# A change to a kernel

A Trainium2 kernel in raw Bass. Each change is traced through the code before it is run; then its result is given, and at the end why.

## The inputs

From the reference program:

~~~python
kernel_name = 'mk_flamingo_gated_d4_seqx_r8_de5c3e'
~~~

The reference program's inputs, by name, type and shape:

~~~text
x: float32 [32, 64, 256]
ctx_2048: float32 [32, 64, 256]
mask_BxSxS2_ff0: float32 [32, 64, 64]
g_xattn: float32 [4]
g_ffn: float32 [4]
L0_xattn_w: float32 [256]
L0_xattn_u: float32 [256]
L0_ffn_Wg: float32 [704, 256]
L0_ffn_Wu: float32 [704, 256]
L0_ffn_Wd: float32 [256, 704]
L0_ffn_Wr: float32 [8, 256]
L0_ffn_Ag: float32 [8, 16, 256]
L0_ffn_Bg: float32 [8, 704, 16]
L0_ffn_Au: float32 [8, 16, 256]
L0_ffn_Bu: float32 [8, 704, 16]
L0_ffn_Ad: float32 [8, 16, 704]
L0_ffn_Bd: float32 [8, 256, 16]
L1_ffn_w_gate_up: float32 [2048, 256]
L1_ffn_w_proj: float32 [256, 1024]
L2_xattn_wq: float32 [256, 256]
L2_xattn_bq: float32 [256]
L2_xattn_wk: float32 [256, 256]
L2_xattn_bk: float32 [256]
L2_xattn_wv: float32 [256, 256]
L2_xattn_bv: float32 [256]
L2_xattn_wo: float32 [256, 256]
L2_xattn_bo: float32 [256]
L2_ffn_gate_w: float32 [1024, 256]
L2_ffn_gate_b: float32 [1024]
L2_ffn_val_w: float32 [1024, 256]
L2_ffn_val_b: float32 [1024]
L2_ffn_out_w: float32 [256, 1024]
L2_ffn_out_b: float32 [256]
L3_xattn_Wq: float32 [64, 64]
L3_xattn_bq: float32 [64]
L3_xattn_Wk: float32 [64, 64]
L3_xattn_bk: float32 [64]
L3_xattn_Wv: float32 [64, 64]
L3_xattn_bv: float32 [64]
L3_xattn_Wo: float32 [64, 64]
L3_xattn_bo: float32 [64]
L3_ffn_W1: float32 [1024, 256]
L3_ffn_W2: float32 [256, 1024]
L3_ffn_W3: float32 [1024, 256]
~~~

## The kernel

This version passes the check below. Parts that the changes do not touch are left out, as marked.

~~~python
import concourse.bass as bass
from concourse import mybir
from contextlib import ExitStack
F32 = mybir.dt.float32
BF16 = mybir.dt.bfloat16
F16 = mybir.dt.float16
I32 = mybir.dt.int32
ACT = mybir.ActivationFunctionType
ALU = mybir.AluOpType
AX = mybir.AxisListType.X
P = 128
BATCH, SEQ, DIM = 32, 64, 256
TOK = BATCH * SEQ
TILES = TOK // P
BT = 4
# ... lines 16 to 29 left out
H3, D3 = 8, 8
class Chain:
# ... lines 32 to 37 left out
    def enter(self, i, links):
        self.loop, self.before = (i, links), self.n
# ... lines 40 to 43 left out
def flamingo_kernel(nc, a, out, phases):
    ctx = ExitStack()
    with ctx:
# ... lines 47 to 51 left out
        bank = [banks[:, i, :] for i in range(8)]
# ... lines 53 to 58 left out
        ones = sb("ones", [P, P])
# ... lines 60 to 294 left out
        def moe_tensor(pe, ph):
            def gate_up(b, m, v):
                m0, ms = MC0[m]
                g, u = bank[2 * (m % 2)], bank[2 * (m % 2) + 1]
                if v == 0:
                    for dst, w in ((g, wgT), (u, wuT)):
                        for c in range(KC):
                            ins = nc.tensor.matmul(dst[0:ms, :], w[:, c, m0:m0 + ms], moe_xT[:, c, :],
                                                   start=c == 0, stop=c == KC - 1, skip_group_check=True)
                else:
                    for dst, w, k in ((g, bgT, v - 1), (u, buT, v + 1)):
                        ins = nc.tensor.matmul(dst[0:ms, :], w[:, m0:m0 + ms], zz[:, k, :],
                                               start=False, stop=True, skip_group_check=True)
                ins.then_inc(moe_gu, 1)
            def down(m):
                m0, ms = MC0[m]
                for t in range(BT):
                    nc.tensor.matmul(bank[4 + t // 2][:, (t % 2) * DIM:(t % 2 + 1) * DIM],
                                     hb[0:ms, 0, m % 2, t * P:(t + 1) * P], wdT[0:ms, m, :],
                                     start=m == 0 and t % 2 == 0, stop=False, skip_group_check=True)
# ... lines 315 to 319 left out
            with pe.Fori(0, BLOCKS) as b:
# ... lines 321 to 333 left out
                for k, w in enumerate((agT, auT)):
# ... lines 335 to 359 left out
                for t in range(BT):
                    ins = nc.tensor.matmul(bank[4 + t // 2][:, (t % 2) * DIM:(t % 2 + 1) * DIM],
                                           dd[:, 0, t * P:(t + 1) * P], bdT,
                                           start=False, stop=True, skip_group_check=True)
# ... lines 364 to 391 left out
        def moe_vector(dve, link, ph):
            def wide(v):
                return v.unsqueeze(2).broadcast_to([P, BT, E0])
# ... lines 395 to 402 left out
            with dve.Fori(0, BLOCKS) as b:
                link.enter(b, MOE_LINKS + LN_LINKS)
# ... lines 405 to 410 left out
                nc.vector.tensor_tensor(pr, lg, wide(rt[:, 0, :]), ALU.subtract).then_inc(shifted, 1)
# ... lines 412 to 415 left out
                d8 = down8.unsqueeze(1).broadcast_to([P, BT, E0])
# ... lines 417 to 428 left out
                nc.vector.tensor_copy(
                    hot_wide.rearrange("p k t (e r) -> p (k t) e r", e=E0),
                    hot.rearrange("p k t e -> p (k t) e").unsqueeze(3).broadcast_to([P, 4 * BT, E0, R0])
# ... lines 432 to 436 left out
                link(nc.vector.tensor_tensor(mm[:, 1, :], mm[:, 1, :], mm[:, 0, :], ALU.subtract))
# ... lines 438 to 468 left out
        def conv_tensor(pe, ph):
            pe.wait_ge(ctx_in, 16)
            pe.wait_ge(pad_ready, 1)
            with pe.Fori(0, BLOCKS) as b:
# ... lines 473 to 479 left out
                for tap in range(TILES - 1, -1, -1):
                    l0 = PAD - 2 - 2 * tap
                    for g in range(G1):
                        rows = slice(SEQ * (g % 2), SEQ * (g % 2) + SEQ)
                        o = bank[4 + g // 2][rows, :].rearrange("p (b l) -> p b l", b=BB)[:, :, l0:SEQ]
                        ins = nc.tensor.matmul(o, ctx_nat[:, tap, g * SEQ:(g + 1) * SEQ],
                                               xg[:, g, :, l0 + 1 + 2 * tap:SEQ + 1 + 2 * tap],
                                               start=tap == TILES - 1, stop=tap == 0)
# ... lines 488 to 505 left out
        def conv_vector(dve, link, ph):
            link(nc.vector.memset(xg[:, :, :, 0:PAD], 0.0))
            nc.vector.memset(xg[SEQ:P, :, :, W1 - 1:W1], 0.0).then_inc(pad_ready, 1)
            with dve.Fori(0, BLOCKS) as b:
                link.enter(b, LN_LINKS)
                dve.wait_ge(xn_ready, BLOCKS * ph + b + 1)
                nc.vector.tensor_copy(
                    xn_twice.rearrange("p t g (w i) -> p (t g) w i", w=2),
                    xn[:, :, :].rearrange("p t (g i) -> p (t g) i", g=G1).unsqueeze(2).broadcast_to([P, BT * G1, 2, SEQ])
# ... lines 515 to 548 left out
        def ternary_abs(pool, link):
# ... lines 550 to 557 left out
            pool.nop().then_inc(abs_ready, 1)
# ... lines 559 to 572 left out
        def ternary_quantise(pool, link):
            pool.wait_ge(mean_ready, PARTS1 // 512)
            link(nc.gpsimd.tensor_scalar(w_mean, w_mean, 1e-8, None, ALU.max))
            for n, dst in enumerate((wgu[:, 0, :], wgu[:, 1, :], wpr[:, :, :].rearrange("p m n -> p (m n)"))):
# ... lines 577 to 579 left out
                link(nc.gpsimd.tensor_tensor(w_wide, w, w_wide, ALU.subtract))
                link(nc.gpsimd.tensor_scalar(w_flag, w_wide, 0.0, None, ALU.is_gt))
                link(nc.gpsimd.tensor_tensor(w_tmp, w_flag, s, ALU.mult))
                link(nc.gpsimd.tensor_tensor(w_tmp, w_tmp, w, ALU.subtract))
# ... lines 584 to 587 left out
            pool.nop().then_inc(tern_ready, 1)
# ... lines 589 to 605 left out
        def ternary_tensor(pe, ph):
            pe.wait_ge(tern_ready, 1)
            def gate_up(b, m):
                if m >= 2:
                    pe.wait_ge(t_h, MC * b + m - 1)
                for half in range(2):
                    for c in range(KC):
                        for n, xs in enumerate((x_hi, x_lo)):
# ... lines 614 to 617 left out
            def down(b, m):
                pe.wait_ge(t_sq, MC * b + m + 1)
                for t in range(BT):
                    nc.tensor.matmul(bank[4 + t // 2][:, (t % 2) * DIM:(t % 2 + 1) * DIM],
                                     h1[:, m % 4, t * P:(t + 1) * P], wpr[:, m, :],
                                     start=m == 0 and t % 2 == 0, stop=m == MC - 1, skip_group_check=True)
                for t in range(BT):
                    ins = nc.tensor.matmul(bank[6][:, t:t + 1], h1s[:, m % 4, t * P:(t + 1) * P], ones[:, 0:1],
                                           start=m == 0 and t == 0, stop=m == MC - 1, skip_group_check=True)
# ... lines 627 to 656 left out
        def ternary_vector(dve, link, ph):
            with dve.Fori(0, BLOCKS) as b:
                link.enter(b, 20 + LN_LINKS)
                dve.wait_ge(t_hi, b + 1)
                for c in range(KC):
                    ins = nc.vector.tensor_tensor(x_lo[:, c, :], bank[4 + c], x_hi[:, c, :], ALU.subtract)
# ... lines 663 to 696 left out
        def had_butterflies(pool, link):
            pool.wait_ge(had_in, 48)
            src, dst = w2n, w2b
            step = 1
            while step < FF3:
                def pairs(v):
                    return v.rearrange("p c (n two h) -> p (c n) two h", two=2, h=step)
                for k, op in enumerate((ALU.add, ALU.subtract)):
                    ins = nc.gpsimd.tensor_tensor(pairs(dst)[:, :, k, :], pairs(src)[:, :, 0, :],
                                                  pairs(src)[:, :, 1, :], op)
                    link(ins)
                src, dst = dst, src
                step *= 2
            assert src is w2n
            pool.nop().then_inc(fwht_ready, 1)
# ... lines 712 to 721 left out
        def had_tensor(pe, ph):
# ... lines 723 to 731 left out
            def gate_up(b, m):
                if m >= 2:
                    pe.wait_ge(f_h, MC * b + m - 1)
                for half, w in enumerate((w1T, w3T)):
# ... lines 736 to 739 left out
            def down(b, m):
                pe.wait_ge(f_h, MC * b + m + 1)
                for t in range(BT):
                    ins = nc.tensor.matmul(bank[4 + t // 2][:, (t % 2) * DIM:(t % 2 + 1) * DIM],
                                           h3[:, m % 4, t * P:(t + 1) * P], w2hT[:, m, :],
                                           start=m == 0 and t % 2 == 0, stop=m == MC - 1, skip_group_check=True)
# ... lines 746 to 776 left out
        def had_vector(dve, link, ph):
            with dve.Fori(0, BLOCKS) as b:
                link.enter(b, LN_LINKS)
# ... lines 780 to 792 left out
        hm2, hm3 = consts[:, 0:H2 // 2], consts[:, 8:8 + H3]
# ... lines 794 to 798 left out
        def quantise(link, src, mid, dst, factor, least, top=None):
            link(nc.vector.tensor_reduce(out=amax[:, :], in_=src, axis=AX, op=ALU.max, apply_absolute_value=True))
# ... lines 801 to 805 left out
            for t in range(BT):
                ins = nc.vector.tensor_scalar(mid[:, t, :], src[:, t, :], qr[:, t:t + 1], ROUND, ALU.mult, ALU.add)
# ... lines 808 to 871 left out
        def attn2_sync(sp, ph):
# ... lines 873 to 875 left out
            for dst, n in ((bq_b, "bq2"), (bv_b, "bv2"), (bo_b, "bo2")):
                sp.dma_start(dst, a[n].rearrange("(o n) -> o n", o=1).broadcast_to([P, DIM])).then_inc(a2_in, 16)
# ... lines 878 to 880 left out
            for k, n in enumerate(("wq2", "wo2")):
                sp.dma_start(w_nat[:, k, :, :], a[n].rearrange("(c p) n -> p c n", p=P)).then_inc(a2_in, 16)
        def attn2_ctx(sp, ph):
            src = a["ctx_t"].rearrange("(c p) (b k) -> p c b k", p=P, k=SEQ)
            with sp.Fori(0, BLOCKS) as b:
                sp.wait_ge(x_done, updated(ph, b))
                for c in range(KC):
                    for w in range(2):
                        sp.dma_start(ctd_[:, c, :, w, :], src[:, c, bass.ds(b * BB, BB), :]).then_inc(ctd_in, 16)
# ... lines 890 to 907 left out
        def attn2_prep_tensor(pe, ph):
            pe.wait_ge(x_done, updated(ph, 0))
            pe.wait_ge(w2_int, 1)
            for k in range(2):
# ... lines 912 to 915 left out
                for o in range(KC):
                    ins = nc.tensor.matmul(bank[2 + k][:, o * P:(o + 1) * P], ones[:, :], diag[:, k, o, :],
                                           start=True, stop=True)
            ins.then_inc(w2_done, 1)
        def attn2_prep_scalar(act):
            act.wait_ge(w2_done, 1)
            for k, (dst, scl) in enumerate(((wqT2, sq_b), (woT2, so_b))):
# ... lines 923 to 925 left out
        def attn2_tensor(pe, ph):
            pe.wait_ge(a2_w_ready, 1)
            def turn_ints(src):
                for c in range(KC):
                    for t in range(BT):
                        ins = nc.tensor.transpose(bf_bank(0)[:, c * BTOK + t * P:c * BTOK + (t + 1) * P],
                                                  src[:, t, c * P:(c + 1) * P], ident_h[:, :])
# ... lines 933 to 940 left out
            def values(b, t):
                if t > 0:
                    pe.wait_ge(v2_ready, BT * b + t)
                for k in range(2):
                    for c in range(KC):
                        ins = nc.tensor.matmul(bank[7][:, k * DIM:(k + 1) * DIM],
                                               ctd[:, c, (2 * t + k) * P:(2 * t + k + 1) * P], wvT2[:, c, :],
                                               start=c == 0, stop=c == KC - 1)
                ins.then_inc(v2_done, 1)
            def scores(b, t):
                if t >= 2:
                    pe.wait_ge(sc_read, BT * b + t - 1)
                for hf in range(2):
                    pe.wait_ge(km_ready, 2 * (BT * b + t) + hf + 1)
                    for k in range(2):
                        rows = slice(k * SEQ, (k + 1) * SEQ)
                        ins = nc.tensor.matmul(bank[2 * (t % 2) + hf][rows, :],
# ... lines 958 to 979 left out
            with pe.Fori(0, BLOCKS) as b:
# ... lines 981 to 991 left out
                values(b, 0)
# ... lines 993 to 1000 left out
                for t in range(BT):
                    if t + 1 < BT:
                        scores(b, t + 1)
                        values(b, t + 1)
# ... lines 1005 to 1037 left out
        def attn2_gpsimd(pool, link, ph):
            with pool.Fori(0, BLOCKS) as b:
                pool.wait_ge(k2_ready, b + 1)
                for t in range(BT):
                    for hf in range(2):
                        if t > 0:
                            pool.wait_ge(scored, 2 * (BT * b + t - 1) + hf + 1)
                        for k in range(2):
                            keys = kT2[:, hf, t * P + k * SEQ:t * P + (k + 1) * SEQ]
                            ins = nc.gpsimd.tensor_tensor(km_[:, hf, k, :, :],
                                                          keys.unsqueeze(1).broadcast_to([P, 8, SEQ]),
                                                          hm2.unsqueeze(2).broadcast_to([P, 8, SEQ]), ALU.mult)
                        ins.then_inc(km_ready, 1)
        def attn2_vector(dve, link, ph):
            dve.wait_ge(masks_in, 16)
            def first(b, t):
# ... lines 1054 to 1056 left out
                for k in range(2):
                    for par in range(2):
                        def heads(v):
                            return v.rearrange("p (h w d) -> p h w d", w=2, d=D2)[:, :, par, :]
                        ins = nc.vector.scalar_tensor_tensor(
                            out=heads(vm[:, t % 2, k * DIM:(k + 1) * DIM]), in0=heads(bank[7][:, k * DIM:(k + 1) * DIM]),
                            scalar=half_of[par], in1=heads(bv_b), op0=ALU.mult, op1=ALU.add)
# ... lines 1064 to 1067 left out
                for hf in range(2):
                    s = sc[:, t % 2, 8 * hf:8 * hf + 8, :]
                    ins = nc.vector.scalar_tensor_tensor(
                        out=s, in0=bank[2 * (t % 2) + hf].rearrange("p (h k) -> p h k", h=8), scalar=D2 ** -0.5,
                        in1=mask[:, bass.ds(BT * b + t, 1), :].broadcast_to([P, 8, SEQ]), op0=ALU.mult, op1=ALU.add)
# ... lines 1073 to 1076 left out
                nc.vector.tensor_tensor(s, s, m2[:, 0, :].unsqueeze(2).broadcast_to([P, H2, SEQ]),
                                        ALU.subtract).then_inc(sc_shift, 1)
            def second(b, t):
# ... lines 1080 to 1085 left out
                nc.vector.tensor_tensor(q_mid[:, t, :].rearrange("p (h d) -> p h d", h=H2),
                                        bank[6][:, (t % 2) * DIM:(t % 2 + 1) * DIM].rearrange("p (h d) -> p h d", h=H2),
                                        m2[:, 1, :].unsqueeze(2).broadcast_to([P, H2, D2]), ALU.mult).then_inc(o2_ready, 1)
            with dve.Fori(0, BLOCKS) as b:
                link.enter(b, ATTN2_LINKS + LN_LINKS)
# ... lines 1091 to 1100 left out
                nc.vector.tensor_tensor(q_mid, q_mid, bq_b.unsqueeze(1).broadcast_to([P, BT, DIM]),
# ... lines 1102 to 1117 left out
                link(nc.vector.tensor_tensor(q_mid, q_mid, bo_b.unsqueeze(1).broadcast_to([P, BT, DIM]), ALU.add))
# ... lines 1119 to 1138 left out
        def bit_sync(sp):
            if "ternary" in phases:
                sp.wait_ge(tern_ready, 1)
            for k, (n, c) in enumerate((("gwT2", KC), ("vwT2", KC), ("owT2", MC))):
                sp.dma_start(raw[:, k * 2048:(k + 1) * 2048].rearrange("p (c n) -> p c n", c=c),
                             a[n].rearrange("(c p) n -> p c n", p=P)).then_inc(bit_raw_in, 16)
            for dst, n, w in ((gb_b[:, 0, :], "gb2", FF2), (gb_b[:, 1, :], "vb2", FF2), (ob_b, "ob2", DIM)):
                sp.dma_start(dst, a[n].rearrange("(o n) -> o n", o=1).broadcast_to([P, w])).then_inc(bit_b_in, 16)
# ... lines 1147 to 1155 left out
        def bit_prep_tensor(pe, ph):
            pe.wait_ge(gam_part_ready, 1)
            pe.wait_ge(x_done, updated(ph, 0))
            nc.tensor.matmul(bank[0][:, 0:3], ones[:, :], gam_part[:, :], start=True, stop=True).then_inc(gam_done, 1)
# ... lines 1160 to 1263 left out
        def bit_vector(dve, link, ph):
            dve.wait_ge(bit_b_in, 48)
            def gate_value(b, t):
                for f in range(2):
# ... lines 1268 to 1271 left out
                    for k, (dst, done) in enumerate(((bg, bg_ready), (bv, bv_ready))):
# ... lines 1273 to 1275 left out
            def to_ints(b, t):
                dve.wait_ge(bh_ready, 8 * b + 2 * t + 2)
                h, j = bh[:, t % 2, :], slice(t % 2, t % 2 + 1)
# ... lines 1279 to 1295 left out
            with dve.Fori(0, BLOCKS) as b:
                link.enter(b, BIT_LINKS + LN_LINKS)
# ... lines 1298 to 1314 left out
        C3 = DIM
        PAIRS3 = ((0, 0), (0, 1), (0, 2), (1, 0), (1, 1), (2, 0))
        RUNS3 = ((0, 3, 0), (3, 2, 1), (5, 1, 2))
        MROW = len(PAIRS3) * D3
        SLOT = SEQ + H3
        bd, at = part(late, 5632, [P, 6, P])
        rope, at = part(late, at, [P, 4, C3])
# ... lines 1322 to 1325 left out
        qS, at = part(work, 0, [P, BT, H3, C3], BF16)
        rot3, at = part(work, at, [P, 2, C3])
        ra3, at = part(work, at, [P, C3])
        rb3, at = part(work, at, [P, C3])
        rest3, at = part(work, at, [P, 2, C3])
        parts3, at = part(work, at, [P, 3, 2, C3], BF16)
        pt3, at = part(work, at, [P, 2, 2, 2 * C3])
        mx3, at = part(work, at, [P, 2, 2, H3])
        mm3, at = part(work, at, [P, 2, 2, 2, H3], BF16)
        mT3, at = part(work, at, [4 * H3, C3], BF16)
        rc3, at = part(work, at, [P, 2, 2, H3])
        KS_AT = 9 * 1024
        assert at <= KS_AT, at
        kS, at = part(work, KS_AT, [P, BT, H3, C3], BF16)
        assert at <= 13 * 1024, at
        vv0, at = part(shelf, 0, [P, 2, 2, H3 * (SLOT + D3)])
        oT3, at = part(shelf, at, [P, C3])
        on3, at = part(shelf, at, [P, 2, P])
        assert at <= 3360, at
        vv1, at = part(late, 0, [P, 2, 2, H3 * (SLOT + D3)])
        cs3, at = part(late, at, [P, BT, C3])
        osb3, at = part(late, at, [SLOT, 2 * C3])
        assert at <= 5632, at
        vv3 = (vv0, vv1)
        scratch = nc.dram_tensor("scratch", (3, 2, D3, 2 * H3, C3), BF16, kind="Internal").ap()
        a3_in = sem("a3_in")
        bd_zero = sem("bd_zero")
        vv_clear = sem("vv_clear")
        cs_ready = sem("cs_ready")
        p3_q = sem("p3_q")
        p3_k = sem("p3_k")
        p3_v = sem("p3_v")
        misc_read = sem("misc_read")
        rot_ready = sem("rot_ready")
        parts_ready = sem("parts_ready")
        parts_out = sem("parts_out")
        stack_in = sem("stack_in")
# ... lines 1363 to 1368 left out
        exp3 = sem("exp3")
        pv3_done = sem("pv3_done")
        o_copied = sem("o_copied")
# ... lines 1372 to 1374 left out
        def attn3_sync(sp):
            sp.wait_ge(bd_zero, 1)
            for n in range(6):
                for k in range(2):
                    rows = slice(k * SEQ, (k + 1) * SEQ)
                    sp.dma_start(bd[rows, n, rows], a["w3T"][n, :, :]).then_inc(a3_in, 16)
            for k in range(2):
                sp.dma_start(b3[k * SEQ:(k + 1) * SEQ, :], a["b3"]).then_inc(a3_in, 16)
            sp.dma_start(rope, a["rope"]).then_inc(a3_in, 16)
            for k in range(2):
                sp.dma_start(bv3[:, k * SEQ:(k + 1) * SEQ],
                             a["bv3"].rearrange("(o n) -> o n", o=1).broadcast_to([P, SEQ])).then_inc(a3_in, 16)
        A3_DMAS = 17
        def attn3_consts(pool, link, ph):
            pool.wait_ge(x_done, updated(max(ph - 1, 0), 0))
            nc.gpsimd.memset(bd, 0.0).then_inc(bd_zero, 1)
            nc.gpsimd.memset(kS, 1.0).then_inc(vv_clear, 1)
            clear_values(link, 0).then_inc(vv_clear, 1)
        def clear_values(link, j):
            link(nc.gpsimd.memset(vv3[j], 0.0))
            sums = vv3[j].rearrange("p s k n -> p (s k) n")[:, :, 0:H3 * (SLOT + 1)]
            return nc.gpsimd.memset(sums.rearrange("p n (h c) -> p n h c", h=H3)[:, :, :, SEQ], 1.0)
# ... lines 1397 to 1409 stand in the diff
            def project(m, t, step, used):
                if used is not None:
                    pe.wait_ge(misc_read, used)
                if step == 2:
                    for h in range(2):
                        ins = nc.tensor.matmul(bank[7][:, h * P:(h + 1) * P], cs3[:, t, h * P:(h + 1) * P],
                                               bd[:, 4, :], start=True, stop=True)
                    ins.then_inc(p3_v, 1)
                    return
                src = xn[:, t, :] if step == 0 else ctx_nat[:, m, :]
                for k in range(2):
                    ins = nc.tensor.matmul(bank[7][:, k * C3:(k + 1) * C3], bd[:, 2 * step + k, :], src,
                                           start=True, stop=True)
                ins.then_inc(p3_q if step == 0 else p3_k, 1)
            def largest(m, i, units):
                if units[0] == 0:
                    pe.wait_ge(stack_in, 16 * STACK_DMAS * (m + 1))
                for u in units:
                    k, tc, hp = u % 2, u // 2 % 2, u // 4
                    rows = stack_rows(k, MROW)
                    if u >= 2 or not isinstance(m, int) or m >= 1:
                        pe.wait_ge(mx_read, 16 * m + u - 1)
                    for h in range(2):
                        ins = nc.tensor.matmul(bank[u % 2][:, h * C3:(h + 1) * C3],
                                               qS[rows, i, 2 * hp + h, tc * P:(tc + 1) * P], kS[rows, i, 2 * hp + h, :],
                                               start=True, stop=True)
                    ins.then_inc(s1_done, 1)
            def turn_largest(m, used):
                pe.wait_ge(m_ready, m + 1)
                pe.wait_ge(misc_read, used)
                for tc in range(2):
                    ins = nc.tensor.transpose(bf_bank(7)[0:4 * H3, tc * P:(tc + 1) * P],
                                              mm3[:, tc, :, :, :].rearrange("p k s h -> p (k s h)"), ident_h[:, :])
                ins.then_inc(m_turned, 1)
            def scores(n, i, h):
                if h == 0:
                    pe.wait_ge(mrow_in, 32 * (n + 1))
                if h >= 2:
                    pe.wait_ge(exp3, 8 * n + h - 1)
                for sc_ in range(2):
                    for k in range(2):
                        rows = stack_rows(k, MROW + 2)
                        ins = nc.tensor.matmul(bank[2 + 2 * (h % 2) + k][:, sc_ * C3:(sc_ + 1) * C3],
# ... lines 1453 to 1515 stand in the diff
            pe.wait_ge(ctx_in, 16)
            project(0, 0, 0, None)
            project(0, 0, 1, 1)
            pe.wait_ge(cs_ready, 1)
            project(0, 0, 2, 2)
            project(1, 1, 0, 3)
            project(1, 1, 1, 4)
            largest(0, 0, range(16))
            turn_largest(0, 5)
            for t in range(BT):
                tile_(0, t)
            with pe.Fori(1, BLOCKS - 1) as b:
                for t in range(BT):
# ... lines 1529 to 1535 stand in the diff
                act.wait_ge(m_turned, m + 1)
                if not isinstance(m, int) or m >= 1:
                    act.wait_ge(mrow_in, 32 * m)
                nc.scalar.activation(mT3, bf_bank(7)[0:4 * H3, 0:C3], ACT.Copy).then_inc(misc_read, 1)
            def turned(m):
                act.wait_ge(on_turned, m + 1)
                if not isinstance(m, int) or m >= 1:
                    act.wait_ge(out3_done, m)
                nc.scalar.activation(oT3, bank[7][:, 0:C3], ACT.Copy).then_inc(misc_read, 1)
            def outputs(m):
                act.wait_ge(pv3_done, H3 * m + H3)
                if not isinstance(m, int) or m >= 1:
                    act.wait_ge(o_turned, m)
                nc.scalar.activation(osb3, bank[6][0:SLOT, :], ACT.Copy).then_inc(o_copied, 1)
            def tile_(b, t):
                n = BT * b + t
                for h in range(H3):
# ... lines 1553 to 1563 stand in the diff
            with act.Fori(1, BLOCKS - 1) as b:
                for t in range(BT):
# ... lines 1566 to 1588 stand in the diff
                    sp.dma_start(qS[k * SEQ + MROW:k * SEQ + MROW + 2, i, :, :],
# ... lines 1590 to 1599 stand in the diff
            largest(0, 0, START3)
            for t in range(BT):
                tile_(0, t)
            with sp.Fori(1, BLOCKS - 1) as b:
                for t in range(BT):
                    tile_(b, t)
            for t in range(BT):
# ... lines 1607 to 1631 stand in the diff
            pool.wait_ge(ctx_in, 16)
            contexts(0)
            split(0)
            split(1)
            clear_values(link, 1).then_inc(vv_clear, 1)
# ... lines 1637 to 1643 stand in the diff
            for t in range(BT):
                tile_(BLOCKS - 1, t)
        def attn3_vector(dve, link, ph):
            dve.wait_ge(a3_in, 16 * A3_DMAS)
            dve.wait_ge(vv_clear, 2)
            link(nc.vector.tensor_scalar(bo3g, b3[:, 4:5], gates[:, 3:4], None, ALU.mult))
# ... lines 1650 to 1656 stand in the diff
                                                         in1=rope[:, 2 * step + k, :], op0=ALU.add, op1=ALU.mult)
                link(ins)
                dve.nop().then_inc(misc_read, 1)
                nc.vector.tensor_tensor(rot3[:, step, :], ra3, rb3, ALU.add).then_inc(rot_ready, 1)
                dve.wait_ge(rot_ready, 2 * m + step + 1)
            def values(m, j):
                dve.wait_ge(p3_v, m + 1)
                v = vv3[j].rearrange("p s k (h c) -> p s k h c", h=H3)
                for h in range(2):
                    ins = nc.vector.tensor_tensor(
                        v[:, h, :, :, 0:D3], bank[7][:, h * P:(h + 1) * P].rearrange("p (b h c) -> p b h c", b=2, h=H3),
                        bv3.rearrange("p (b h c) -> p b h c", b=2, h=H3), ALU.add)
                ins.then_inc(misc_read, 1)
            def largest(m, units):
                for u in units:
                    k, tc, hp = u % 2, u // 2 % 2, u // 4
                    dve.wait_ge(s1_done, 16 * m + u + 1)
                    nc.vector.tensor_reduce(out=mx3[:, tc, k, 2 * hp:2 * hp + 2],
                                            in_=bank[u % 2].rearrange("p (h s) -> p h s", h=2), axis=AX,
                                            op=ALU.max).then_inc(mx_read, 1)
            def split_largest(m):
                dve.wait_ge(mx_read, 16 * m + 16)
                if not isinstance(m, int) or m >= 1:
                    dve.wait_ge(m_turned, m)
                link(nc.vector.tensor_scalar(mm3[:, :, :, 0, :], mx3, -1.0, None, ALU.mult))
                nc.vector.scalar_tensor_tensor(out=mm3[:, :, :, 1, :], in0=mx3, scalar=-1.0, in1=mm3[:, :, :, 0, :],
                                               op0=ALU.mult, op1=ALU.subtract).then_inc(m_ready, 1)
                dve.wait_ge(m_ready, m + 1)
            def divide(m):
                dve.wait_ge(o_turned, m + 1)
                if not isinstance(m, int) or m >= 1:
                    dve.wait_ge(on_turned, m)
                o = bank[7][:, 0:4 * SLOT].rearrange("p (k t c) -> p k t c", k=2, t=2)
                link(nc.vector.reciprocal(rc3, o[:, :, :, SEQ:SLOT]))
                for tc in range(2):
                    ins = nc.vector.tensor_tensor(
                        on3[:, tc, :].rearrange("p (b h c) -> p b h c", b=2, h=H3),
                        o[:, :, tc, 0:SEQ].rearrange("p b (h c) -> p b h c", h=H3),
                        rc3[:, :, tc, :].unsqueeze(3).broadcast_to([P, 2, H3, D3]), ALU.mult)
                ins.then_inc(misc_read, 1)
            def update(m, used, done):
                dve.wait_ge(out3_done, m + 1)
                xs = x[:, m, :]
                nc.vector.scalar_tensor_tensor(out=xs, in0=bank[7][:, 0:C3], scalar=gates[:, 3:4], in1=xs,
                                               op0=ALU.mult, op1=ALU.add).then_inc(misc_read, 1)
                dve.wait_ge(misc_read, used + 1)
                ins = nc.vector.tensor_scalar(xs, xs, bo3g[:, 0:1], None, ALU.add)
                if done:
                    ins.then_inc(x_done, 1)
                else:
# ... lines 1707 to 1735 stand in the diff
            rotate(0, 0, p3_q)
            rotate(0, 1, p3_k)
            values(0, 0)
            rotate(1, 0, p3_q)
            rotate(1, 1, p3_k)
            largest(0, range(16))
            split_largest(0)
            for t in range(BT):
                tile_(0, t)
            with dve.Fori(1, BLOCKS - 1) as b:
                link.enter(b - 1, 5 * BT - 1 + LN_LINKS)
                for t in range(BT):
                    tile_(b, t)
            link.leave(BLOCKS - 2)
            for t in range(BT):
                tile_(BLOCKS - 1, t)
            divide(TILES - 1)
            update(TILES - 1, misc_before(TILES, 4), True)
# ... lines 1754 to 1758 left out
        def _(sp):
            sp.dma_start(x[:, :, :], a["x"].rearrange("(t p) d -> p t d", p=P)).then_inc(x_in, 16)
            sp.dma_start(consts[:, :], a["consts"]).then_inc(consts_in, 16)
            for i, n in enumerate(("g_xattn", "g_ffn")):
                g = a[n].rearrange("(o n) -> o n", o=1).broadcast_to([P, 4])
# ... lines 1764 to 1791 left out
        def _(pe):
            pe.wait_ge(consts_ready, 1)
            for ph, name in enumerate(phases):
# ... lines 1795 to 1805 left out
        def _(act):
# ... lines 1807 to 1809 left out
            for ph, name in enumerate(phases):
# ... lines 1811 to 1818 left out
        def _(pool):
            link = Chain(pool, pool_step)
            link(nc.gpsimd.memset(ident[:, :], 0.0))
            link(nc.gpsimd.memset(ones[:, :], 1.0))
# ... lines 1823 to 1843 left out
        def _(dve):
            link = Chain(dve, dve_step)
            dve.wait_ge(x_in, 16)
            dve.nop().then_inc(x_done, 1)
# ... lines 1848 to 1851 left out
            for ph, name in enumerate(phases):
# ... lines 1853 to 1859 left out
def layouts(inputs):
    import numpy as np
    def rows(v):
# ... lines 1863 to 1865 left out
    swap = np.arange(H3 * D3).reshape(H3, 2, D3 // 2)[:, ::-1].reshape(-1)
    def rotary():
        freq = 1.0 / 10000.0 ** (np.arange(0, D3, 2, dtype=np.float32) / np.float32(D3))
        angle = np.tile(freq, 2)[np.arange(P) % D3].astype(np.float32)[:, None] * np.arange(DIM, dtype=np.float32)[None]
        cos, sin = np.cos(angle.astype(np.float64)), np.sin(angle.astype(np.float64))
        sin = np.where((np.arange(P) % D3 < D3 // 2)[:, None], -sin, sin)
        return np.stack([cos * D3 ** -0.5, sin * D3 ** -0.5, cos, sin], 1).astype(np.float32)
    def head_masks():
# ... lines 1874 to 1876 left out
        m[p, 8 + p % SEQ // D3] = 1
        m[p, 16 + p // SEQ] = 1
        return m
    i = {k: np.asarray(v) for k, v in inputs.items()}
    d = {
        "x": rows(i["x"].reshape(TOK, DIM)),
        "ctx_t": rows(i["ctx_2048"].reshape(TOK, DIM).T),
        "ctx": rows(i["ctx_2048"].reshape(TOK, DIM)),
        "wgT0": rows(i["L0_ffn_Wg"].T), "wuT0": rows(i["L0_ffn_Wu"].T), "wdT0": rows(i["L0_ffn_Wd"].T),
        "wrT0": rows(i["L0_ffn_Wr"].T),
        "agT0": rows(i["L0_ffn_Ag"].reshape(ER, DIM).T), "auT0": rows(i["L0_ffn_Au"].reshape(ER, DIM).T),
        "adT0": rows(i["L0_ffn_Ad"].reshape(ER, FF0).T),
        "bg0": rows(i["L0_ffn_Bg"].transpose(0, 2, 1).reshape(ER, FF0)),
        "bu0": rows(i["L0_ffn_Bu"].transpose(0, 2, 1).reshape(ER, FF0)),
        "bd0": rows(i["L0_ffn_Bd"].transpose(0, 2, 1).reshape(ER, DIM)),
        "wguT1": rows(i["L1_ffn_w_gate_up"].T), "wpT1": rows(i["L1_ffn_w_proj"].T),
        "w1T3": rows(i["L3_ffn_W1"].T), "w3T3": rows(i["L3_ffn_W3"].T), "w2_3": i["L3_ffn_W2"],
        "consts": head_masks(), "mask": rows(i["mask_BxSxS2_ff0"].reshape(TOK, SEQ)),
        "wq2": i["L2_xattn_wq"], "wo2": i["L2_xattn_wo"],
        "wkT2": rows(i["L2_xattn_wk"].T), "wvT2": rows(i["L2_xattn_wv"].T),
        "bq2": i["L2_xattn_bq"], "bv2": i["L2_xattn_bv"], "bo2": i["L2_xattn_bo"],
        "bk2": rows(columns(i["L2_xattn_bk"])),
        "gwT2": rows(i["L2_ffn_gate_w"].T), "vwT2": rows(i["L2_ffn_val_w"].T), "owT2": rows(i["L2_ffn_out_w"].T),
        "gb2": i["L2_ffn_gate_b"], "vb2": i["L2_ffn_val_b"], "ob2": i["L2_ffn_out_b"],
        "w3T": rows(np.stack([i["L3_xattn_Wq"].T, i["L3_xattn_Wq"][swap].T, i["L3_xattn_Wk"].T,
                              i["L3_xattn_Wk"][swap].T, i["L3_xattn_Wv"].T, i["L3_xattn_Wo"].T])),
        "b3": rows(np.stack([i["L3_xattn_bq"], i["L3_xattn_bq"][swap], i["L3_xattn_bk"],
# ... lines 1904 to 1906 left out
        "wu": rows(np.stack([columns(i["L0_xattn_w"]), columns(i["L0_xattn_u"])], 1)),
# ... lines 1908 to 1910 left out
def kernel(**inputs):
# ... lines 1912 to 1915 left out
    aps = {n: nc.dram_tensor(n, v.shape, mybir.dt.from_np(v.dtype), kind="ExternalInput").ap()
           for n, v in arrays.items()}
    out = nc.dram_tensor("out", (TOK, DIM), F32, kind="ExternalOutput").ap()
# ... lines 1919 to 1921 left out
~~~

## The check

Each version is built for the chip and then run in the instruction-level simulator with its race detector on. The run must end, and the outputs must be finite and agree with the reference within bounds. A version can fail by a data race, a semaphore race, a deadlock, NaN or inf, wrong values, a read of memory that it has not written, or a refusal by the build. The simulator fills memory that was never written with NaN and refuses most reads of bytes that still belong to an earlier tile.

## Change 1, to the kernel above

~~~diff
--- before.py
+++ after.py
@@ -1397,13 +1397,18 @@
         def has_step(n, step):
             if not isinstance(n, int):
                 return True
-            ahead = (None, 2, None, 2, None, 1, 1)[step]
+            ahead = (2, None, 2, None, None, 1, 1)[step]
             return n >= 1 if ahead is None else n + ahead < TILES
         START3 = 6
         def misc_before(n, step):
             if not isinstance(n, int):
                 return 7 * n + START3 - 3 + step
             return START3 + sum(has_step(i, s) for i in range(n + 1) for s in range(7) if (i, s) < (n, step))
+        ORDER3 = (("s0 u0", "u1", "u2"), ("u3", "s1 u4", "u5"), ("u6", "s2 u7", "u8"), ("u9", "s3 u10", "u11"),
+                  ("u12", "s4 u13", "u14"), ("u15", "", "s5"), ("", "s6", ""), ("", "", ""))
+        def items(slot, n):
+            found = [(i[0], int(i[1:])) for i in slot.split()]
+            return [(kind, v) for kind, v in found if has_step(n, v if kind == "s" else 5)]
         def stack_rows(k, rows):
             return slice(k * SEQ, k * SEQ + rows)
         def attn3_tensor(pe, ph):
@@ -1453,63 +1458,64 @@
                                                kS[rows, i, h, sc_ * P:(sc_ + 1) * P], qS[rows, i, h, :],
                                                start=True, stop=True)
                 ins.then_inc(s2_done, 1)
-            def weigh(n, j, h):
-                pe.wait_ge(exp3, 8 * n + h + 1)
-                if h == 0 and (not isinstance(n, int) or n >= 1):
-                    pe.wait_ge(o_copied, n)
-                for k in range(2):
-                    for sc_ in range(2):
-                        ins = nc.tensor.matmul(bank[6][0:SLOT, k * C3:(k + 1) * C3],
-                                               vv3[j][:, sc_, k, h * SLOT:(h + 1) * SLOT],
-                                               pt3[:, h % 2, k, sc_ * C3:(sc_ + 1) * C3],
-                                               start=h == 0 and k == 0 and sc_ == 0, stop=h == H3 - 1 and sc_ == 1,
-                                               skip_group_check=True)
-                ins.then_inc(pv3_done, 1)
+            def weigh(n, j, h, k):
+                if k == 0:
+                    pe.wait_ge(exp3, 8 * n + h + 1)
+                    if h == 0 and (not isinstance(n, int) or n >= 1):
+                        pe.wait_ge(o_copied, n)
+                for sc_ in range(2):
+                    ins = nc.tensor.matmul(bank[6][0:SLOT, k * C3:(k + 1) * C3],
+                                           vv3[j][:, sc_, k, h * SLOT:(h + 1) * SLOT],
+                                           pt3[:, h % 2, k, sc_ * C3:(sc_ + 1) * C3],
+                                           start=h == 0 and k == 0 and sc_ == 0, stop=h == H3 - 1 and sc_ == 1,
+                                           skip_group_check=True)
+                if k == 1:
+                    ins.then_inc(pv3_done, 1)
             def finish(n, step):
-                if step == 0:
+                if step == 1:
                     pe.wait_ge(o_copied, n)
                 pe.wait_ge(misc_read, misc_before(n, step))
-                if step == 0:
+                if step == 1:
                     for k in range(2):
                         for tc in range(2):
                             c0 = k * C3 + tc * P
                             ins = nc.tensor.transpose(bank[7][:, (2 * k + tc) * SLOT:(2 * k + tc + 1) * SLOT],
                                                       osb3[:, c0:c0 + P], ident[0:SLOT, 0:SLOT])
                     ins.then_inc(o_turned, 1)
-                elif step == 2:
+                elif step == 3:
                     for tc in range(2):
                         ins = nc.tensor.transpose(bank[7][:, tc * P:(tc + 1) * P], on3[:, tc, :], ident[:, :])
                     ins.then_inc(on_turned, 1)
                 else:
                     nc.tensor.matmul(bank[7][:, 0:C3], bd[:, 5, :], oT3, start=True, stop=True).then_inc(out3_done, 1)
             def small(n, b, t, step):
-                if not has_step(n, step):
-                    return
                 used = misc_before(n, step)
-                if step in (0, 2, 4):
+                if step in (1, 3, 4):
                     finish(n, step)
+                elif step == 5:
+                    turn_largest(n + 1, used)
                 elif step == 6:
-                    turn_largest(n + 1, used)
-                elif step == 5:
                     if t == BT - 1:
                         pe.wait_ge(cs_ready, b + 2)
                     project(n + 1, (t + 1) % BT, 2, used)
                 else:
-                    if step == 1 and t == BT - 2:
+                    if step == 0 and t == BT - 2:
                         pe.wait_ge(xn_ready, BLOCKS * ph + b + 2)
                     project(n + 2, (t + 2) % BT, step // 2, used)
-            UNITS3 = (range(0, 2), range(2, 4), range(4, 7), range(7, 10), range(10, 13), range(13, 16), (), ())
             def tile_(b, t):
-                n, j = BT * b + t, t % 2
+                n = BT * b + t
                 for h in range(H3):
                     scores(n, t, h)
-                    if h >= 1:
-                        weigh(n, j, h - 1)
-                    if h < 7:
-                        small(n, b, t, h)
-                    if UNITS3[h] and has_step(n, 6):
-                        largest(n + 1, (t + 1) % BT, UNITS3[h])
-                weigh(n, j, H3 - 1)
+                    for place, slot in enumerate(ORDER3[h]):
+                        if place > 0 and h > 0:
+                            weigh(n, t % 2, h - 1, place - 1)
+                        elif place > 0 and has_step(n, 1):
+                            weigh(n - 1, (t + 1) % 2, H3 - 1, place - 1)
+                        for kind, v in items(slot, n):
+                            if kind == "s":
+                                small(n, b, t, v)
+                            else:
+                                largest(n + 1, (t + 1) % BT, (v,))
             pe.wait_ge(a3_in, 16 * A3_DMAS)
             pe.wait_ge(x_done, updated(ph, 0))
             pe.wait_ge(xn_ready, BLOCKS * ph + 1)
@@ -1529,7 +1535,9 @@
                     tile_(b, t)
             for t in range(BT):
                 tile_(BLOCKS - 1, t)
-            for step in (0, 2, 4):
+            for k in range(2):
+                weigh(TILES - 1, 1, H3 - 1, k)
+            for step in (1, 3, 4):
                 finish(TILES, step)
         def attn3_scalar(act, link, ph):
             def largest(m):
@@ -1553,11 +1561,12 @@
                     act.wait_ge(s2_done, H3 * n + h + 1)
                     o = banks[:, 2 + 2 * (h % 2):4 + 2 * (h % 2), :]
                     nc.scalar.activation(pt3[:, h % 2, :, :], o, ACT.Exp).then_inc(exp3, 1)
-                    if h == 2 and has_step(n, 2):
+                    if h == 0 and has_step(n, 1):
+                        outputs(n - 1)
+                    if h == 3 and has_step(n, 3):
                         turned(n - 1)
-                    if h == 6 and has_step(n, 6):
+                    if h == 5 and has_step(n, 5):
                         largest(n + 1)
-                outputs(n)
             largest(0)
             for t in range(BT):
                 tile_(0, t)
@@ -1566,23 +1575,23 @@
                     tile_(b, t)
             for t in range(BT):
                 tile_(BLOCKS - 1, t)
+            outputs(TILES - 1)
             turned(TILES - 1)
         STACK_DMAS = 4 * len(RUNS3)
         def attn3_dmas(sp, ph):
             def stack(m, i):
-                sp.wait_ge(parts_ready, m + 1)
-                for s in range(3):
-                    for z in range(2):
+                for z, stacks in enumerate((qS, kS)):
+                    sp.wait_ge(parts_ready, 2 * m + z + 1)
+                    for s in range(3):
                         sp.dma_start(scratch[s, z].rearrange("d g t -> g d t"), parts3[:, s, z, :]).then_inc(parts_out, 16)
-                sp.wait_ge(parts_out, 96 * m + 96)
-                for k in range(2):
-                    heads = slice(k * H3, (k + 1) * H3)
-                    for c0, n, s in RUNS3:
-                        rows = slice(k * SEQ + c0 * D3, k * SEQ + (c0 + n) * D3)
-                        q = scratch[s:s + 1, 0, :, heads, :].rearrange("s d h t -> s d (h t)")
-                        sp.dma_start(qS[rows, i, :, :], q.broadcast_to([n, D3, H3 * C3])).then_inc(stack_in, 16)
-                        kk = scratch[0:n, 1, :, heads, :].rearrange("s d h t -> s d (h t)")
-                        sp.dma_start(kS[rows, i, :, :], kk).then_inc(stack_in, 16)
+                    sp.wait_ge(parts_out, 96 * m + 48 * z + 48)
+                    for k in range(2):
+                        heads = slice(k * H3, (k + 1) * H3)
+                        for c0, n, s in RUNS3:
+                            rows = slice(k * SEQ + c0 * D3, k * SEQ + (c0 + n) * D3)
+                            src = (scratch[s:s + 1] if z == 0 else scratch[0:n])[:, z, :, heads, :]
+                            src = src.rearrange("s d h t -> s d (h t)").broadcast_to([n, D3, H3 * C3])
+                            sp.dma_start(stacks[rows, i, :, :], src).then_inc(stack_in, 16)
             def largest(m, i, used):
                 sp.wait_ge(misc_read, used)
                 for k in range(2):
@@ -1590,10 +1599,10 @@
                                  mT3[2 * k * H3:2 * (k + 1) * H3, :]).then_inc(mrow_in, 16)
             def tile_(b, t):
                 n = BT * b + t
-                if has_step(n, 1):
+                if has_step(n, 0):
                     stack(n + 2, (t + 2) % BT)
-                if has_step(n, 6):
-                    largest(n + 1, (t + 1) % BT, misc_before(n, 6) + 1)
+                if has_step(n, 5):
+                    largest(n + 1, (t + 1) % BT, misc_before(n, 5) + 1)
             sp.wait_ge(vv_clear, 1)
             stack(0, 0)
             stack(1, 1)
@@ -1607,25 +1616,25 @@
                 tile_(BLOCKS - 1, t)
         def attn3_gpsimd(pool, link, ph):
             def split(m):
-                pool.wait_ge(rot_ready, 2 * m + 2)
                 if not isinstance(m, int) or m >= 1:
                     pool.wait_ge(parts_out, 96 * m)
                     pool.wait_ge(stack_in, 16 * STACK_DMAS * m)
-                one = ones[:, 0:1].unsqueeze(2).broadcast_to([P, 2, C3])
-                link(nc.gpsimd.tensor_tensor(parts3[:, 0, :, :], rot3, one, ALU.mult))
-                link(nc.gpsimd.tensor_tensor(rest3, rot3, parts3[:, 0, :, :], ALU.subtract))
-                link(nc.gpsimd.tensor_tensor(parts3[:, 1, :, :], rest3, one, ALU.mult))
-                ins = nc.gpsimd.tensor_tensor(parts3[:, 2, :, :], rest3, parts3[:, 1, :, :], ALU.subtract)
-                link(ins)
-                pool.nop().then_inc(parts_ready, 1)
+                one = ones[:, 0:1].broadcast_to([P, C3])
+                for z in range(2):
+                    pool.wait_ge(rot_ready, 2 * m + z + 1)
+                    p = [parts3[:, s, z, :] for s in range(3)]
+                    link(nc.gpsimd.tensor_tensor(p[0], rot3[:, z, :], one, ALU.mult))
+                    link(nc.gpsimd.tensor_tensor(rest3[:, z, :], rot3[:, z, :], p[0], ALU.subtract))
+                    link(nc.gpsimd.tensor_tensor(p[1], rest3[:, z, :], one, ALU.mult))
+                    nc.gpsimd.tensor_tensor(p[2], rest3[:, z, :], p[1], ALU.subtract).then_inc(parts_ready, 1)
             def contexts(b):
                 nc.gpsimd.tensor_tensor(cs3, ctx_nat[:, bass.ds(BT * b, BT), :],
                                         ones[:, 0:1].unsqueeze(2).broadcast_to([P, BT, C3]), ALU.mult).then_inc(cs_ready, 1)
             def tile_(b, t):
                 n = BT * b + t
-                if has_step(n, 1):
+                if has_step(n, 0):
                     split(n + 2)
-                if t == BT - 2 and has_step(n, 1):
+                if t == BT - 2 and has_step(n, 0):
                     pool.wait_ge(p3_v, BT * b + BT)
                     contexts(b + 1)
             pool.wait_ge(x_done, updated(ph, 0))
@@ -1637,7 +1646,7 @@
             for t in range(BT):
                 tile_(0, t)
             with pool.Fori(1, BLOCKS - 1) as b:
-                link.enter(b - 1, 4 * BT)
+                link.enter(b - 1, 6 * BT)
                 for t in range(BT):
                     tile_(b, t)
             link.leave(BLOCKS - 2)
@@ -1650,7 +1659,7 @@
             def rotate(m, step, ready):
                 dve.wait_ge(ready, m + 1)
                 if step == 0 and (not isinstance(m, int) or m >= 1):
-                    dve.wait_ge(parts_ready, m)
+                    dve.wait_ge(parts_ready, 2 * m)
                 for k, tmp in enumerate((ra3, rb3)):
                     ins = nc.vector.scalar_tensor_tensor(out=tmp, in0=bank[7][:, k * C3:(k + 1) * C3],
                                                          scalar=b3[:, 2 * step + k:2 * step + k + 1],
@@ -1707,29 +1716,21 @@
                     link(ins)
             def tile_(b, t):
                 n = BT * b + t
-                if has_step(n, 0):
-                    divide(n - 1)
-                if has_step(n, 6):
-                    largest(n + 1, range(0, 2))
-                if has_step(n, 1):
-                    rotate(n + 2, 0, p3_q)
-                if has_step(n, 6):
-                    largest(n + 1, range(2, 7))
-                if has_step(n, 3):
-                    rotate(n + 2, 1, p3_k)
-                if has_step(n, 6):
-                    largest(n + 1, range(7, 10))
-                if has_step(n, 4):
-                    update(n - 1, misc_before(n, 4), t == 0)
-                if has_step(n, 6):
-                    largest(n + 1, range(10, 13))
-                if has_step(n, 5):
-                    if isinstance(n, int) and n == 0:
-                        dve.wait_ge(vv_clear, 3)
-                    values(n + 1, (t + 1) % 2)
-                if has_step(n, 6):
-                    largest(n + 1, range(13, 16))
-                    split_largest(n + 1)
+                for kind, v in [i for head in ORDER3 for slot in head for i in items(slot, n)]:
+                    if kind == "u":
+                        largest(n + 1, (v,))
+                    elif v in (0, 2):
+                        rotate(n + 2, v // 2, (p3_q, p3_k)[v // 2])
+                    elif v == 1:
+                        divide(n - 1)
+                    elif v == 4:
+                        update(n - 1, misc_before(n, 4), t == 0)
+                    elif v == 5:
+                        split_largest(n + 1)
+                    elif v == 6:
+                        if isinstance(n, int) and n == 0:
+                            dve.wait_ge(vv_clear, 3)
+                        values(n + 1, (t + 1) % 2)
                 if t == 1:
                     dve.wait_ge(p3_q, BT * b + BT)
                     normalise(link, (b + 1) % BLOCKS)
~~~

### Trace

1. Hunks in order.
- `has_step`/`misc_before`/`ORDER3`/`items`: renumber the seven bank 7 steps. 0 is q project, 1 output transpose, 2 k project, 3 `on3` transpose, 4 output matmul, 5 `turn_largest`, 6 v project.
- PE: `weigh` is split by `k`, head 7 moves into the next tile, and `finish`, `small` and `tile_` are renumbered (banks 0-7, `misc_read`, `exp3`, `pv3_done`, `vv3`, `pt3`).
- PE tail: two last `weigh` calls.
- ACT: `outputs(n - 1)` after exp 0, `turned` at h 3, `largest` at h 5.
- SP: `stack` per z (`parts_ready` two per tile, `parts_out` 48 per half, `stack_in`).
- Pool: `split` per z, link count 6*BT.
- DVE: `parts_ready` 2*m, and the tile walks `ORDER3`.

2. Counts. With TILES = 16, tile 0 has steps 0, 2, 5, 6 (four) and tiles 1..13 have all seven. The integer form gives misc_before(4, 0) = 6 + 4 + 21 = 31; the symbolic form gives 7*4 + 6 - 3 = 31. They agree. Tile 14 has 1, 3, 4, 5, 6. Tile 15 has 1, 3, 4. For `finish(TILES, ...)`, has_step(16, 0) and has_step(16, 2) are False, so the tail counts hold as well.

3. Does delaying head 7 expose the score banks? `scores(n, 0)` overwrites banks 2 and 3, last read by exp(n-1, 6). The PE has already passed `pe.wait_ge(exp3, 8 * n + h + 1)` for head 6 at h = 7 of tile n-1. `scores(n, 1)` overwrites banks 4 and 5 after weigh(n-1, 7, 0) waited for exp3 = 8n. Both close.

4. Probability buffer `pt3`: exp(n, 0) writes half 0 after `s2_done` of scores(n, 0), which follows weigh(n-1, 6). exp(n, 1) writes half 1 after scores(n, 1), which follows weigh(n-1, 7, 1). The Trainium skill's TensorE page states that MATMULs complete in program order, so both hold.

5. Bank 6 and `osb3`: weigh(n, 0) waits o_copied >= n, given by outputs(n-1), which ACT runs after exp(n, 0). outputs(n-1) waits pv3_done = 8n, reached at h = 0 place 2 of tile n. There is no cycle: scores(n, 0) needs none of it. The start flag still falls only on the first matmul of bank 6; the k = 1 columns find clear bits and overwrite. Sound.

6. SP and Pool. Tile m: z = 0 waits parts_ready 2m+1 and parts_out 96m+48; z = 1 waits 2m+2 and 96m+96. Three DMAs of 16 make 48, and z = 1 DMAs are issued only after the z = 0 wait, so no count can be met by the wrong increments. `split(m)` waits parts_out 96m and stack_in 192m before touching `parts3`, which also protects `scratch`. `rot3` reuse waits parts_ready 2m, both halves of m-1. Pool links: three per z, six per tile, matching `6 * BT`. For z = 1 the source is already [n, D3, ...], so its broadcast is an identity.
The slot (t+2) % 4 rewritten by stack(n+2) was last read by tile n-2; q projection of n+2 follows those matmuls on the PE. Closed.

7. Order agreement PE/DVE/ACT: PE and DVE both meet s0, u0..u3, s1, u4..u6, s2, u7..u9, s3, u10..u12, s4, u13..u15, s5, s6. ACT serves s3 at h 3 and s5 at h 5, while PE issues those before scores of h 4 and 6. `mx_read` waits 16m+u-1 match one reduce per unit. No deadlock appears. DVE links stay five per tile less one at t = 0.

8. WAR on `vv3`: values(n+1) writes vv3[(t+1) % 2], last read by weigh(n-1, 7) at h = 0. It waits for p3_v from h = 6 of the same tile. This closes.

9. RAW on `vv3`: which PE wait covers values(n) before weigh(n, 0, 0)? values(n) is step 6 of tile n-1, now the last misc step. In a middle tile, `small` step 0 at h = 0 waits misc_before(n, 0), which counts it. That closes tiles up to 13.

10. Tile 14 has no step 0. At h = 0 place 2, u2 of m = 15 waits mx_read 16*15 + 1 = 241. That is DVE's reduce for u0 of m = 15, which follows values(14) on the VectorE FIFO. It closes indirectly.

11. Tile 15 has no step 0 and no u items. The PE runs scores(15, 0), weigh(14, 7, 0), weigh(14, 7, 1), scores(15, 1). Then at place 1 of h = 1 the loop calls `weigh(n, t % 2, h - 1, place - 1)`, that is weigh(15, 1, 0, 0), before the items `s1`. It reads `vv3[j][:, sc_, k, h * SLOT:(h + 1) * SLOT]` with j = 1, k = 0, h = 0. DVE's values(15, 1) writes the first D3 columns of exactly that range.

12. Can any wait reached by then carry values(15)?
- misc_before(14, 5) = 6 + 4 + 91 + 3 = 104. SP's mrow DMA for tile 15 waits misc_read 105, the `mT3` copy. values(15) makes it 106.
- scores(15, 0) waits mrow_in 512, which rests on 105 only.
- exp3 121 rests on `s2_done` and ACT's own order. ACT's largest(15) is the 105th read, before values(15).
- o_copied 15 rests on pv3_done 120 and o_turned 14, both PE work.
- Last `mx_read` is 256, from u15 in tile 14, which DVE runs before step 6.
- p3_v goes from PE to DVE, the wrong direction.
The first PE wait covering it is s1's misc_before(15, 1) = 6 + 4 + 91 + 5 = 106, placed after the k = 0 matmuls. The k = 1 half is covered; k = 0 is not.

13. Before the change, values was step 5 and `turn_largest` step 6 in tile 14 waited on its misc_read, so the PE had the ordering. The renumbering removed that. The v projection is at h = 6 of tile 14, so in time the DVE write probably lands first and the numbers would be right; the missing ordering remains on every schedule.

14. Other places: `cs3` rewriting waits p3_v BT*b+BT, and its readers wait cs_ready b+2. `xn` rewriting waits p3_q BT*b+BT. Both close. Bank 7 uses stay serial by `misc_read`.

15. Weighing: the only open access is the SBUF read of `vv3[1]` by weigh(15, 1, 0, 0) against values(15, 1), certain to be unordered. No deadlock, build refusal or miscounted semaphore precedes it. The forecast is a data race reported in the last tile.

Verdict before the run: it fails with a data race (chance of passing: 8 in 100).

### Result

The version failed with a data race.

~~~text
RaceCondition: Single-core race (core 0)
READ(sb_late) without proper synchronization with prior op WRITE(sb_late) which is DVE instruction #2473, but this READ is only synchronized with DVE instructions through #2472.
Prior Instruction I-8538 : DVE TensorTensor wait:S[p3_v]>=16 out=[dt.float32@sb_late_set:[[8192, 128], [80, 16], [1, 8]]] in=[dt.float32@banks_set+3584:[[4096, 128], [1, 128]], dt.float32@sb_late_set+7424:[[8192, 128], [1, 128]]] op=AluOpType.add 
Current Instruction I-3605 :  PE Matmult wait:S[o_copied]>=15 out=[dt.float32@banks_set+3072:[[4096, 72], [1, 256]]] in=[dt.float32@sb_work_set+6400:[[13312, 128], [1, 256]], dt.float32@sb_late_set:[[8192, 128], [1, 72]]] start_tensor_calc=True stop_tensor_calc=False tile_size=(128, 128) tile_position=(0, 0) 
  Fi
~~~

## Trying a fix

Steps 11 and 12 found this: `p3_v` >= 16 marks the DVE write as values(15), and `o_copied` >= 15 marks the PE read as weigh(15, 1, 0, 0). A repair must put a `misc_read` wait of 106 before that first k = 0 matmul.

~~~diff
--- before.py
+++ after.py
@@ -1462,4 +1462,6 @@
                 if k == 0:
                     pe.wait_ge(exp3, 8 * n + h + 1)
+                    if h == 0:
+                        pe.wait_ge(misc_read, misc_before(n, 0))
                     if h == 0 and (not isinstance(n, int) or n >= 1):
                         pe.wait_ge(o_copied, n)
~~~

`misc_before(15, 0)` is 106, the increment of values(15); the PE issued its v projection in tile 14, so the wait cannot deadlock. Where step 0 exists, the PE already waited for the same count there, so its later increment is ordered after the counted ones. The schedule stays as the change set it. The remaining risk is a fault hidden in the rest of tile 15 or the tail, whose counts 109 to 111 agree. Chance of passing: 91 in 100.

The patched version passed the check.

The run confirms that the added wait orders the read in the simulator; the patched version was not run on a chip. The patch cures the fault: `values(15, 1)` must land before the k = 0 half reads it. In tiles 0 to 14 waits passed earlier already cover the `values` write of the same tile, so the line binds in tile 15 alone. The "must" before the patch is too strict: any wait ahead of that matmul that cannot be met until `values(15, 1)` has written would do. It gives up no part of the change. The printed code shows no other place to mend.

## Why change 1 failed

A read must be ordered after the write that fills its bytes on every schedule. The rule comes from the message, and the Trainium skill's architecture page also calls unsynchronised access to the same memory a real hazard. Before the change `values` was step 5, and `turn_largest` in tile 14 waited for its increment, 105 in that numbering. Whether a chip would read old values is unclear; nothing guarantees that the write lands first.

The trace in hindsight. The forecast was right, and by the true cause. Steps 11 and 12 decided it and hold. Steps 9 and 10 rightly show why tiles up to 13, and tile 14 through `mx_read` 241, are covered. Step 13's "probably lands first" is a guess that no run on a chip shows. The `xn` remark in step 14 leans on `normalise`, whose body is left out. That the patched version passes settles, for the simulator only, the doubts closed in steps 3 to 8.

To carry over. When steps that share one counting semaphore are reordered, recheck, above all in iterations where some steps drop out, that each consumer still passes, before its first read, a wait that cannot be met until its producer has written. That wait may be on another semaphore, as `mx_read` in tile 14 shows.
